# A change to a kernel

A Trainium2 kernel in raw Bass. Each change is traced through the code before it is run; then its result is given, and at the end why.

## The inputs

From the reference program:

~~~python
kernel_name = 'mk_prb_d2_jaxref_r8_741ee9'
~~~

The reference program's inputs, by name, type and shape:

~~~text
L0_attn_x: float32 [4, 1024, 128]
L0_attn_wq: float32 [128, 128]
L0_attn_bq: float32 [128]
L0_attn_wk: float32 [128, 128]
L0_attn_bk: float32 [128]
L0_attn_wv: float32 [128, 128]
L0_attn_bv: float32 [128]
L0_attn_wo: float32 [128, 128]
L0_attn_bo: float32 [128]
L0_ffn_router_w: float32 [7, 128]
L0_ffn_routing_bias: float32 [7]
L0_ffn_sw1: float32 [352, 128]
L0_ffn_sw2: float32 [128, 352]
L0_ffn_sw3: float32 [352, 128]
L0_ffn_ew1: float32 [7, 352, 128]
L0_ffn_ew2: float32 [7, 128, 352]
L0_ffn_ew3: float32 [7, 352, 128]
L1_attn_w_in: float32 [384, 128]
L1_attn_b_in: float32 [384]
L1_attn_w_out: float32 [128, 128]
L1_attn_b_out: float32 [128]
L1_ffn_theta: float32 [128, 128]
L1_ffn_phi: float32 [128, 128]
L1_ffn_theta_noise: float32 [128, 128]
L1_ffn_phi_noise: float32 [128, 128]
~~~

## The kernel

This version passes the check below. Parts that the changes do not touch are left out, as marked.

~~~python
from contextlib import ExitStack
import concourse.bass as bass
import numpy as np
from concourse import mybir
F32 = mybir.dt.float32
BF16 = mybir.dt.bfloat16
I32 = mybir.dt.int32
U32 = mybir.dt.uint32
ALU = mybir.AluOpType
ACT = mybir.ActivationFunctionType
AX = mybir.AxisListType.X
P = 128
B, N, D = 4, 1024, 128
H = 16
HD = D // H
NT = N // P
HEADS = B * H
GROUP = 4
GROUPS = HEADS // GROUP
PER_BATCH = H // GROUP
E, I = 7, 352
NE = E + 1
EPS = 1e-5
VW = HD + 1
CH = NT
CHG = GROUP * CH
PAIRS = [(a, b) for b in range(3) for a in range(3 - b)]
SUM_ROW = len(PAIRS) * HD
ROWS = SUM_ROW + 6
KROWS = 72
# ... lines 31 to 33 left out
JOBS = 6
SHARED = B * NT
FIRST_JOBS, LAST_JOBS = 3, 14
TILES = JOBS * (LAST_JOBS - FIRST_JOBS + 1)
# ... lines 38 to 50 left out
TWO_PI = [6.28125, 0.0019350051879882812, 3.0199159819e-07]
MAGIC = 12582912.0
HALVES = [slice(0, 512), slice(512, 1024)]
def bcast(ap, axis, n):
    return ap.unsqueeze(axis).to_broadcast([*ap.shape[:axis], n, *ap.shape[axis:]])
class Chain:
    def __init__(self, eng, sem, base=0):
        self.eng, self.sem, self.count = eng, sem, base
    def step(self, instruction):
        instruction.then_inc(self.sem, 1)
        self.count += 1
    def wait(self):
        self.eng.wait_ge(self.sem, self.count)
class Order:
    def __init__(self, full, free, tiles):
        self.full, self.free, self.tiles = full, free, tiles
# ... lines 67 to 71 left out
    def begin(self, pe, key, slot=None):
        if slot is None:
            slot, self.slot = self.slot, (self.slot + 1) % RING
        if self.turn[slot]:
            pe.wait_ge(self.free[slot], self.turn[slot])
        self.of[key] = (self.made, slot, self.turn[slot])
        self.made, self.turn[slot] = self.made + 1, self.turn[slot] + 1
        return self.tiles[slot]
    def filled(self, eng, key):
        made, slot, _ = self.of[key]
        eng.wait_ge(self.full, made + 1)
        return self.tiles[slot]
    def release(self, key):
        return self.free[self.of[key][1]]
    def emptied(self, eng, key):
        _, slot, turn = self.of[key]
        eng.wait_ge(self.free[slot], turn + 1)
# ... lines 89 to 92 left out
def build(nc, d):
    with ExitStack() as ctx, ExitStack() as scores_ctx, ExitStack() as room:
        left = lambda n, s, t=F32: ctx.enter_context(nc.sbuf_tensor(n, s, t))
        right = lambda n, s, t=F32: room.enter_context(nc.sbuf_tensor(n, s, t, side="right"))
        sem = lambda n: nc.alloc_semaphore(name=n)
# ... lines 98 to 106 left out
        fixed = packed("fixed", left)
        ident = fixed["ident"]
        LG, odds, WT = left("LG", [P, B * NT, E]), left("odds", [P, B * NT, E]), left("WT", [P, B * NT, 2])
        pos, expert = left("pos", [P, B * NT], U32), left("expert", [1, TILES], I32)
        flag, within, counted_in = left("flag", [1, 1], I32), left("within", [P, 4]), left("counted_in", [1, 1])
        ones_col, power, bq0s = left("ones_col", [P, 1]), left("power", [P, 1]), left("bq0s", [P, 1])
        stats, mv, rstd = left("stats", [P, NT, 6]), left("mv", [P, NT, 2]), left("rstd", [P, NT])
        stk0 = [left(f"stk0_{i}", [KROWS, 2, N], BF16) for i in range(2)]
# ... lines 115 to 122 left out
        S = [scores(f"scores{i}", [P, CH * N]) for i in range(GROUP - 1)]
        with ExitStack() as own:
            setup = lambda n, s, t=F32: own.enter_context(nc.sbuf_tensor(n, s, t))
            ang, noise, turns = (setup(n, [P, 2, D]) for n in ("ang", "noise", "turns"))
            limit = packed("limit", setup)
            cs0, masked, row_sums = setup("cs0", [P, 2 * D]), setup("masked", [P, 4 * D]), setup("row_sums", [P, 4])
# ... lines 129 to 131 left out
        with ExitStack() as own:
            late_room = lambda n, s, t=F32: own.enter_context(nc.sbuf_tensor(n, s, t))
            EX = [late_room(f"exp{i}", [P, 2, N]) for i in range(NT // 2)]
            X = [None] + [late_room(f"X{b}", [P, NT, D]) for b in range(1, B)]
# ... lines 136 to 138 left out
        early = packed("early", right)
        x0 = [right(f"x0_{i}", [P, NT, D]) for i in range(2)]
        xt0, qf0, kf0 = right("xt0", [P, N]), right("qf0", [P, N]), right("kf0", [P, N])
        qp0, kp0 = right("qp0", [P, 3, N], BF16), right("kp0", [P, 3, N], BF16)
        sq, sk = right("sq", [P, N]), right("sk", [P, N])
        sums, sump = right("sums", [64, N]), right("sump", [64, 3, N], BF16)
        vt = right("vt", [P, H, NT, VW])
# ... lines 146 to 155 left out
        cs = right("cs", [P, 2 * D])
# ... lines 157 to 159 left out
        qp1, kp1 = right("qp1", [P, 3, N], BF16), right("kp1", [P, 3, N], BF16)
        stk1 = [right(f"stk1_{i}", [KROWS, 2, N], BF16) for i in range(GROUP)]
# ... lines 162 to 164 left out
        ri = at[:, :, :].rearrange("p (t a) c -> p t a c", a=2)
        psum = lambda c, n, s: c.enter_context(nc.psum_tensor(n, s, F32))
        ring = [psum(ctx, f"ring{i}", [P, N]) for i in range(RING)]
        with ExitStack() as own:
# ... lines 169 to 176 stand in the diff
        dve_steps, held, flag_ready = sem("dve_steps"), sem("held"), sem("flag_ready")
        pool_steps = sem("pool_steps")
        ring_full = sem("ring_full")
        ring_free = [sem(f"ring_free{i}") for i in range(RING + 1)]
# ... lines 181 to 191 stand in the diff
            sem(n) for n in ("root_done", "exp_done", "pv_done", "ot_ready", "turned", "rden_ready", "att_ready",
                             "att_out"))
        router_in, clipped, odds_ready, chosen, routed, tok_in, placed = (
            sem("r_" + n) for n in ("router_in", "clipped", "odds_ready", "chosen", "routed", "tok_in", "placed"))
        w_in, w_rest, xj_in, h1_done, gate_done, tanh_done, part_done, hid_done, y_out, y_stored = (
            sem("j_" + n) for n in ("w_in", "w_rest", "xj_in", "h1_done", "gate_done", "tanh_done", "part_done",
                                    "hid_done", "y_out", "y_stored"))
        late_in, X_in, at_in, ysh_in, yro_in = (sem("b_" + n) for n in ("late_in", "X_in", "at_in", "ysh_in", "yro_in"))
        based, att_added, shared_added, routed_added, var1, std1, xn1_ready, biased = (
            sem("b_" + n) for n in ("based", "att_added", "shared_added", "routed_added", "var", "std", "xn", "biased"))
        q_split1, k_split1, q_stored1, k_stored1, v1_out, mixed, mag_half = (
            sem("b_" + n) for n in ("q_split", "k_split", "q_stored", "k_stored", "v", "mixed", "mag_half"))
        zeroed1, exp1_done, summed, inv_done, w_done, weighed = (
            sem("a1_" + n) for n in ("zeroed", "exp", "summed", "inv", "w", "weighed"))
        stk1_in = [sem(f"stk1_in{i}") for i in range(GROUP)]
        mag_root, mag_added, f_added, out_done = (sem("f_" + n) for n in ("mag_root", "mag_added", "added", "out"))
        g_in, g_s, g_copied, g_root, g_max, g_exp, g_turn, g_pt, g_pv, g_rd, g_att, g_out, g_slot = (
            sem("g_" + n) for n in ("in", "s", "copied", "root", "max", "exp", "turn", "pt", "pv", "rd", "att",
                                    "out", "slot"))
        g1_in, g1_s, g1_max, g1_neg, g1_exp, g1_free = (
            sem("g1_" + n) for n in ("in", "s", "max", "neg", "exp", "free"))
        Q, K = 0, 1
        first_order = Order(ring_full, ring_free, [*(r[:] for r in ring), aux[:]])
        rows_of = lambda name, lo, n: d[name][lo:lo + n, :].rearrange("(t p) c -> p t c", p=P)
        def load_tokens(sp, o, b):
            if b >= 2:
                sp.wait_ge(xg_stored, 16 * (b - 1))
                o.emptied(sp, ("turn0", b - 2))
            sp.dma_start(x0[b % 2][:, :, :], rows_of("x", b * N, N)).then_inc(x_in[b % 2], 16)
# ... lines 221 to 244 stand in the diff
            sp.wait_ge(sum_stored, 32 * (b + 1))
            sp.wait_ge(v_stored, 16 * (b + 1))
        def pe_turn0(pe, o, b):
            tile = o.begin(pe, ("turn0", b))
            for t in range(NT):
                pe.wait_ge(xn_ready, NT * b + t + 1)
                mm = nc.tensor.transpose(tile[:, t * P:(t + 1) * P], x0[b % 2][:, t, :], ident)
            mm.then_inc(ring_full, 1)
        def pe_project0(pe, o, b, name):
            tile = o.begin(pe, (name + "0", b))
            o.emptied(pe, ("turn0", b))
            for cols in HALVES:
                mm = nc.tensor.matmul(tile[:, cols], early["w" + name + "0"], xt0[:, cols], start=True, stop=True)
            mm.then_inc(ring_full, 1)
        def pe_value0(pe, o, b):
            tile = o.begin(pe, ("v0", b))
            for t in range(NT):
                mm = nc.tensor.matmul(tile[:, t * P:(t + 1) * P], xt0[:, t * P:(t + 1) * P], early["wv0"],
                                      start=True, stop=True)
            mm.then_inc(ring_full, 1)
        def pe_route0(pe, o, b):
            tile = o.begin(pe, ("route0", b))
            for t in range(NT):
                mm = nc.tensor.matmul(tile[:, t * 8:t * 8 + E], xt0[:, t * P:(t + 1) * P], early["rw"],
                                      start=True, stop=True)
            mm.then_inc(ring_full, 1)
        def pe_sums0(pe, o, b):
            tile = o.begin(pe, ("sums0", b))
            if b:
# ... lines 274 to 280 stand in the diff
            mm.then_inc(ring_full, 1)
        def dve_stats0(dve, chain, b, t):
            if t == 0:
                dve.wait_ge(x_in[b % 2], 16 * (b // 2 + 1))
                dve.wait_ge(xn_ready, NT * b)
            st = nc.vector.bn_stats(stats[:, t, :], x0[b % 2][:, t, :])
            if t == NT - 1:
                chain.step(st)
        def dve_variance(dve, chain, ready):
# ... lines 290 to 294 left out
            nc.vector.tensor_scalar(mv[:, :, 1], mv[:, :, 1], EPS, None, ALU.add).then_inc(ready, 1)
        def pool_deviation(pool, n, ready, done):
            pool.wait_ge(ready, n + 1)
            nc.gpsimd.tensor_tensor(rstd[:], mv[:, :, 1], power[:].to_broadcast([P, NT]), ALU.pow).then_inc(done, 1)
        def normalise0(eng, which, b):
            eng.wait_ge(std_ready, b + 1)
            for t in range(NT):
                which.tensor_scalar(x0[b % 2][:, t, :], x0[b % 2][:, t, :], mv[:, t, 0:1], rstd[:, t:t + 1],
                                    ALU.subtract, ALU.mult).then_inc(xn_ready, 1)
        def dve_keep_turned0(dve, o, b):
            tile = o.filled(dve, ("turn0", b))
            nc.vector.tensor_copy(xt0[:], tile).then_inc(o.release(("turn0", b)), 1)
        def dve_keep_q0(dve, o, b):
            tile = o.filled(dve, ("q0", b))
            dve.wait_ge(q_split, b)
            nc.vector.tensor_scalar(qf0[:], tile, -2.0, bq0s[:], ALU.mult, ALU.add).then_inc(o.release(("q0", b)), 1)
        def dve_keep_k0(dve, o, b):
            tile = o.filled(dve, ("k0", b))
            dve.wait_ge(k_split, b)
            nc.vector.tensor_scalar(kf0[:], tile, early["bk0"], None, ALU.add).then_inc(o.release(("k0", b)), 1)
        def dve_keep_v0(dve, o, b):
            tile = o.filled(dve, ("v0", b))
            dve.wait_ge(v_stored, 16 * b) if b else dve.wait_ge(filled_const, 3)
# ... lines 318 to 320 left out
            va.then_inc(o.release(("v0", b)), 1)
        def dve_keep_route0(dve, o, b):
            tile = o.filled(dve, ("route0", b))
            nc.vector.tensor_tensor(LG[:, b * NT:(b + 1) * NT, :], tile[:, 0:64].rearrange("p (t e) -> p t e", e=8)[:, :, 0:E],
                                    bcast(fixed["rb"], 1, NT), ALU.add).then_inc(o.release(("route0", b)), 1)
        def dve_keep_sums0(dve, o, b):
            tile = o.filled(dve, ("sums0", b))
            dve.wait_ge(sump_ready, b)
            nc.vector.tensor_copy(sums[:], tile[0:64, :]).then_inc(o.release(("sums0", b)), 1)
        def pool_split0(pool, chain, f, parts, done):
# ... lines 331 to 336 left out
            nc.gpsimd.tensor_tensor(parts[:, 2, :], f, parts[:, 1, :], ALU.subtract).then_inc(done, 1)
        def dve_split(dve, chain, f, parts, done):
# ... lines 339 to 344 left out
            nc.vector.tensor_tensor(parts[:, 2, :], f, parts[:, 1, :], ALU.subtract).then_inc(done, 1)
        def pool_qk0(pool, o, chain, b):
            o.emptied(pool, ("sums0", b - 1))
            o.emptied(pool, ("q0", b))
            nc.gpsimd.tensor_tensor(sq[:], qf0[:], qf0[:], ALU.mult)
            o.emptied(pool, ("k0", b))
            nc.gpsimd.tensor_tensor(sk[:], kf0[:], kf0[:], ALU.mult).then_inc(sq_ready, 1)
            pool.wait_ge(q_stored, 48 * b)
            pool_split0(pool, chain, qf0[:], qp0, q_split)
            pool.wait_ge(k_stored, 48 * b)
            pool_split0(pool, chain, kf0[:], kp0, k_split)
        def pool_sums0(pool, o, chain, b):
            o.emptied(pool, ("sums0", b))
# ... lines 358 to 401 stand in the diff
            sp.dma_start(stk0[slot][SUM_ROW:ROWS], d["sums0"][n]).then_inc(done, 16)
        def load_values(sp, n, place):
            sp.dma_start(val[place][:], d["v0"][n].rearrange("p (j w) -> p j w", w=VW)).then_inc(val_in[place], 16)
        def pe_scores0(pe, o, group, place, j):
# ... lines 406 to 408 left out
            tile = o.begin(pe, ("qk", group, place, j))
            for cols in HALVES:
                mm = nc.tensor.matmul(tile[:, cols], stk0[slot][:, K, j * P:(j + 1) * P], stk0[slot][:, Q, cols],
                                      start=True, stop=True)
            mm.then_inc(ring_full, 1)
        def pe_values0(pe, group, place, j):
            if j == 0:
# ... lines 416 to 420 left out
                else:
                    pe.wait_ge(filled_const, 2)
# ... lines 423 to 434 left out
        def dve_keep_distances(dve, o, group, place, j):
# ... lines 436 to 438 left out
            elif place == GROUP - 1 and j == 0:
                dve.wait_ge(cs_stored, 16)
                dve.wait_ge(ones_stored, 32)
            nc.vector.tensor_scalar(S[place][:, j * N:(j + 1) * N], tile, 1e-12, None,
                                    ALU.max).then_inc(o.release(("qk", group, place, j)), 1)
        def dve_take_out(dve, group, place):
            dve.wait_ge(pv_done, CHG * group + (place + 1) * CH)
            nc.vector.tensor_copy(ot[:], pvb[place % 2][:, 0:256]).then_inc(ot_ready, 1)
        def dve_divide(dve, group, place):
# ... lines 448 to 451 left out
            nc.vector.reciprocal(rden[:, place, :], t[:, :, HD]).then_inc(rden_ready, 1)
            dve.wait_ge(rden_ready, GROUP * group + place + 1)
            nc.vector.tensor_tensor(attg[:, :, place * HD:(place + 1) * HD], t[:, :, 0:HD],
                                    bcast(rden[:, place, :], 2, HD), ALU.mult).then_inc(att_ready, 1)
        def pool_store_out(pool, group):
            pool.wait_ge(att_ready, GROUP * (group + 1))
            for t in range(2):
                dst = d["att0"][group].rearrange("(c t p) w -> t p c w", c=4, t=2)[t]
                pool.dma_start(dst, attg[:, 4 * t:4 * t + 4, :]).then_inc(att_out, 16)
        def act_root(act, o, group, place):
            o.emptied(act, ("qk", group, place, CH - 1))
            nc.scalar.activation(S[place][:], S[place][:], ACT.Sqrt).then_inc(root_done, 1)
        def act_first_root(act, o, place):
            for j in range(1, CH, 2):
                o.emptied(act, ("qk", 0, place, j))
                part = S[place][:, (j - 1) * N:(j + 1) * N]
                root = nc.scalar.activation(part, part, ACT.Sqrt)
            root.then_inc(root_done, 1)
        def act_exp0(act, group, place):
            act.wait_ge(root_done, GROUP * group + place + 1)
            nc.scalar.activation(S[place][:], S[place][:], ACT.Exp, scale=-1.0).then_inc(exp_done, 1)
        def clear_places(sp):
            sp.wait_ge(filled_const, 1)
            for n in range(0, PLACES, NT):
                sp.dma_start(d["xg"][(SHARED + n) * P:(SHARED + n + NT) * P, :]
                             .rearrange("(p a t) c -> p a (t c)", p=P, t=2), bcast(zeros, 1, NT // 2)
                             ).then_inc(places_clear, 16)
# ... lines 479 to 481 left out
        def part(rows, *shape):
# ... lines 483 to 496 left out
        def act_odds(act):
            act.wait_ge(clipped, 1)
            nc.scalar.activation(pr, LG[:, :, :], ACT.Exp, scale=-1.0).then_inc(odds_ready, 1)
# ... lines 500 to 553 left out
        def dve_place(dve, o, chain):
            o.emptied(dve, ("rank", 0))
            step, now = 1, 0
            while step < TOK:
                src, dst = run[now], run[1 - now]
# ... lines 559 to 625 left out
        def load_jobs(sp, o, v):
# ... lines 627 to 630 left out
            first = (v - FIRST_JOBS) * JOBS
# ... lines 632 to 705 left out
        def pool_store_jobs(pool, o, v):
            o.emptied(pool, ("down", v))
            first = (v - FIRST_JOBS) * JOBS
# ... lines 709 to 760 left out
        def dve_add_shared(dve, o, b, t):
# ... lines 762 to 764 left out
            add = nc.vector.scalar_tensor_tensor(out=X[b][:, t, :], in0=ysh[:, t, :], scalar=WT[:, b * NT + t, 0:1],
# ... lines 766 to 768 left out
        def dve_add_routed(dve, b, t):
# ... lines 770 to 772 left out
            add = nc.vector.scalar_tensor_tensor(out=X[b][:, t, :], in0=yro[:, t, :], scalar=WT[:, b * NT + t, 1:2],
# ... lines 774 to 845 left out
        def dve_square_mix(dve, o, b, i):
            tile = o.filled(dve, ("mix", b, i))
            dve.wait_ge(mag_half, 2 * b + i)
            parts = tile.rearrange("p (t a c) -> p t a c", a=2, c=D)
# ... lines 850 to 894 left out
        def dve_weigh(dve, u, sums_ready, count):
            side, b = u % 2, u // PER_BATCH
# ... lines 897 to 941 left out
        def general0(eng, which):
# ... lines 943 to 946 left out
            with eng.Fori(0, GROUPS) as u:
                with eng.Fori(0, GROUP) as h:
                    n = u * GROUP + h
                    if which == "sp":
                        eng.wait_ge(g_att, NT * n + 1)
                        eng.wait_ge(zeroed, 2)
# ... lines 953 to 958 left out
                    if which == "pool":
                        eng.wait_ge(g_att, NT * (n + 1) + 1)
                        eng.dma_start(d["att0"][bass.ds(u, 1), :, bass.ds(h * HD, HD)]
                                      .rearrange("o (t p) w -> p (o t) w", p=P),
                                      attg[:, :, 0:HD]).then_inc(g_out, 16)
                        eng.wait_ge(g_out, 16 * (n + 1))
                        eng.sem_inc(g_slot, 1)
                    for i in range(NT) if which in ("pe", "act", "dve") else ():
# ... lines 967 to 985 left out
                        if which == "dve":
# ... lines 987 to 990 left out
                            nc.vector.tensor_reduce(mcol[:], S[0][:, 0:N], axis=AX, op=ALU.min).then_inc(g_max, 1)
                            eng.wait_ge(g_turn, k + 1)
                            nc.vector.tensor_copy(S[1][:, 0:N], ring[1][:]).then_inc(g_pt, 1)
                            eng.wait_ge(g_pv, k + 1)
                            nc.vector.reciprocal(rden[:, 0, 0:1], pvb[0][:, HD:VW]).then_inc(g_rd, 1)
# ... lines 996 to 998 left out
                            nc.vector.tensor_scalar(attg[:, i, 0:HD], pvb[0][:, 0:HD], rden[:, 0, 0:1], None,
                                                    ALU.mult).then_inc(g_att, 1)
                        if which == "act":
                            eng.wait_ge(g_copied, k + 1)
                            nc.scalar.activation(S[0][:, 0:N], S[0][:, 0:N], ACT.Sqrt).then_inc(g_root, 1)
                            eng.wait_ge(g_max, k + 1)
                            nc.scalar.activation(S[0][:, 0:N], S[0][:, 0:N], ACT.Exp, bias=mcol[:],
                                                 scale=-1.0).then_inc(g_exp, 1)
        def general1(eng, which, u):
            for h in range(GROUP):
# ... lines 1009 to 1014 left out
                for i in range(NT):
# ... lines 1016 to 1022 left out
                    if which == "dve":
# ... lines 1024 to 1026 left out
                        nc.vector.tensor_scalar(neg[:], top[:], -SCALE1, None, ALU.mult).then_inc(g1_neg, 1)
# ... lines 1028 to 1044 left out
        def by_guard(eng, general, fast):
            eng.wait_ge(flag_ready, 1)
            exceeded = eng.value_load(flag[0:1, 0:1], min_val=0, max_val=1)
            with eng.If(exceeded != 0):
# ... lines 1049 to 1075 stand in the diff
            def general(pe):
                o = general_order
                for b in range(1, B):
                    pe_turn0(pe, o, b)
                    for name in "qk":
                        pe_project0(pe, o, b, name)
                    pe_value0(pe, o, b)
                    pe_route0(pe, o, b)
                    pe_sums0(pe, o, b)
# ... lines 1085 to 1194 left out
            general_order, fast_order = o.again(), o.again()
            orders.extend([general_order, fast_order])
            by_guard(pe, general, fast)
        general_order, fast_order = orders
# ... lines 1199 to 1223 stand in the diff
                        load_tokens(sp, o, b)
                    store_tokens(sp, b)
                    store_prepared(sp, o, b)
                wait_prepared(sp, B - 1)
                sp.wait_ge(ones_stored, 32)
                sp.wait_ge(cs_stored, 16)
                sp.wait_ge(xg_stored, 16 * B)
                sp.wait_ge(places_clear, 16 * (PLACES // NT))
                general0(sp, "sp")
                load_shared_weights(sp)
                load_router(sp)
                load_own_tokens(sp)
                load_other_weights(sp)
                for v in range(FIRST_JOBS, LAST_JOBS + 1):
# ... lines 1238 to 1250 left out
                for b in range(B):
                    sp.wait_ge(mag_added, b + 1)
                    store_result(sp, b)
                sp.wait_ge(out_done, 16 * B)
# ... lines 1255 to 1270 stand in the diff
                        n = r * GROUP + place
                        if n + 2 < HEADS:
                            stack(n + 2)
# ... lines 1274 to 1279 stand in the diff
                            if r < B - 1:
                                store_tokens(sp, r + 1)
                                if r + 2 < B:
                                    load_tokens(sp, o, r + 2)
                            if r == FIRST_JOBS:
                                wait_prepared(sp, B - 1)
                                sp.wait_ge(xg_stored, 16 * B)
                                load_router(sp)
                                load_shared_weights(sp)
                                load_jobs(sp, o, r)
                                load_own_tokens(sp)
                            if FIRST_JOBS < r <= LAST_JOBS:
                                load_jobs(sp, o, r)
                            if r == FIRST_JOBS + 3:
                                load_other_weights(sp)
                            if r == LAST_JOBS + 1:
                                o.emptied(sp, ("up", LAST_JOBS, JOBS - 1))
# ... lines 1297 to 1307 left out
                for n in range(HEADS):
# ... lines 1309 to 1319 left out
                    if n + GROUP < HEADS:
                        if (n + GROUP) % H == 0:
# ... lines 1322 to 1326 left out
                o.emptied(sp, ("fwo", B - 1))
                store_result(sp, B - 1)
                sp.wait_ge(out_done, 16 * B)
# ... lines 1330 to 1339 stand in the diff
                for v in range(FIRST_JOBS, LAST_JOBS + 1):
                    act_tanh(act, general_order, v)
                act_magnitudes(act)
                for u in range(GROUPS):
                    general1(act, "act", u)
            def fast(act):
# ... lines 1346 to 1356 left out
                for n in range(HEADS):
                    if n == (B - 1) * H + MAG_HEAD:
                        act_magnitudes(act)
                    for i in range(NT):
                        act_exp1(act, o, n, i)
# ... lines 1362 to 1374 stand in the diff
                    pool_deviation(pool, b, var_ready, std_ready)
                    normalise0(pool, nc.gpsimd, b)
                    pool_qk0(pool, o, chain, b)
# ... lines 1378 to 1394 left out
            def fast(pool):
# ... lines 1396 to 1420 left out
                for b in range(1, B):
                    pool_base(pool, b)
                    pool_gather(pool, b)
                    pool_deviation(pool, b, var1, std1)
# ... lines 1425 to 1429 left out
                    pool_add_magnitudes(pool, o, b, b < B - 1)
            by_guard(pool, general, fast)
        @block.vector
# ... lines 1433 to 1476 stand in the diff
            chain.step(nc.vector.scalar_tensor_tensor(out=masked[:], in0=masked[:], scalar=-1.0, in1=masked[:],
                                                      op0=ALU.mult, op1=ALU.max))
            chain.wait()
            for i in range(4):
                piece = masked[:, i * P:(i + 1) * P]
                g = nc.vector.scalar_tensor_tensor(out=piece, in0=piece, scalar=1.0, in1=limit["heads"],
                                                   op0=ALU.mult, op1=ALU.mult, accum_out=row_sums[:, i:i + 1])
            chain.step(g)
            chain.wait()
            for layer in range(2):
                cols = slice(2 * layer, 2 * layer + 2)
# ... lines 1488 to 1493 stand in the diff
            first_order.emptied(dve, ("count", 0))
            chain.step(nc.vector.tensor_scalar(counted_in[:], counted_in[:], 4.0 * P - 0.5, None, ALU.is_lt))
            chain.wait()
            nc.vector.tensor_copy(flag[:], counted_in[:]).then_inc(flag_ready, 1)
            done = chain.count
            def prepare0(o, chain, b):
                for t in range(NT):
                    dve_stats0(dve, chain, b, t)
                dve_variance(dve, chain, var_ready)
# ... lines 1503 to 1527 left out
            def general(dve):
# ... lines 1529 to 1533 left out
                dve.wait_ge(cs_stored, 16)
# ... lines 1535 to 1683 left out
def kernel(L0_attn_x, L0_attn_wq, L0_attn_bq, L0_attn_wk, L0_attn_bk, L0_attn_wv, L0_attn_bv,
# ... lines 1685 to 1726 left out
    for pack, kinds in PACKS.items():
# ... lines 1728 to 1732 left out
    for layer in "01":
        d["stack" + layer] = nc.dram_tensor("stack" + layer, (HEADS * HD, len(PAIRS), 2, N), BF16,
                                            kind="Internal").ap()
    d["sums0"] = nc.dram_tensor("sum_rows0", (HEADS, 6, 2, N), BF16, kind="Internal").ap()
    for n in ("xg", "yg"):
        d[n] = nc.dram_tensor(n, (TILES * P, D), F32, kind="Internal").ap()
    d["cs"] = nc.dram_tensor("cs_rows", (P, 2 * D), F32, kind="Internal").ap()
    d["v0"] = nc.dram_tensor("v0", (HEADS, P, NT * VW), F32, kind="Internal").ap()
    d["att0"] = nc.dram_tensor("att0", (GROUPS, N, GROUP * HD), F32, kind="Internal").ap()
# ... lines 1742 to 1745 left out
~~~

## The check

Each version is built for the chip and then run in the instruction-level simulator with its race detector on. The run must end, and the outputs must be finite and agree with the reference within bounds. A version can fail by a data race, a semaphore race, a deadlock, NaN or inf, wrong values, a read of memory that it has not written, or a refusal by the build. The simulator fills memory that was never written with NaN and refuses most reads of bytes that still belong to an earlier tile. The race detector takes semaphore waits and drains, with what follows from them, as order. Queue order serves between TensorE's matmuls and transposes, except in the row-tile case below; on another engine it does not order a compute instruction's write after an earlier compute instruction's read, whatever the distance. It also counts as data races, when nothing orders them, two engines on one PSUM bank and 32-partition quadrant, reads included; two matmuls from different row tiles of one tiling mode into one bank and quadrant; and two Pool instructions in which different Q7 cores both read or both write the same 16 partitions, the cores being counted from each operand's start partition. A wait on an engine's compute instruction covers its earlier compute instructions. Most reads of SBUF or PSUM bytes last written under another tensor's name are refused, padding included.

## Change 1, to the kernel above

~~~diff
--- before.py
+++ after.py
@@ -169,8 +169,8 @@
             pvb = [psum(own, f"pvb{i}", [P, 512]) for i in range(2)]
         with ExitStack() as own:
             aux = psum(own, "aux", [P, N])
-        angles_in, early_in, fixed_in, limit_in, cs_stored = (
-            sem(n) for n in ("angles_in", "early_in", "fixed_in", "limit_in", "cs_stored"))
+        angles_in, early_in, fixed_in, limit_in, rows_in, cs_stored = (
+            sem(n) for n in ("angles_in", "early_in", "fixed_in", "limit_in", "rows_in", "cs_stored"))
         reduced, trig_done, filled_const, ones_made, ones_stored, places_clear, zeroed, scaled = (
             sem(n) for n in ("reduced", "trig_done", "filled_const", "ones_made", "ones_stored", "places_clear",
                              "zeroed", "scaled"))
@@ -181,11 +181,13 @@
         x_in = [sem(f"x_in{i}") for i in range(2)]
         var_ready, std_ready, xn_ready, xg_stored = (
             sem(n) for n in ("var_ready", "std_ready", "xn_ready", "xg_stored"))
-        qk_f, sq_ready, q_split, k_split, sump_ready = (
-            sem(n) for n in ("qk_f", "sq_ready", "q_split", "k_split", "sump_ready"))
+        sq_ready, q_split, k_split, sump_ready = (
+            sem(n) for n in ("sq_ready", "q_split", "k_split", "sump_ready"))
+        root_first, q_ready, k_ready, sk_ready, qr_ready, q_half, first_stored, ang_steps = (
+            sem(n) for n in ("root_first", "q_ready", "k_ready", "sk_ready", "qr_ready", "q_half", "first_stored",
+                             "ang_steps"))
         q_stored, k_stored, sum_stored, v_stored = (
             sem(n) for n in ("q_stored", "k_stored", "sum_stored", "v_stored"))
-        kr_ready, k_half = sem("kr_ready"), sem("k_half")
         stk_in = [sem(f"stk_in{i}") for i in range(2)]
         val_in = [sem(f"val_in{i}") for i in range(GROUP)]
         root_done, exp_done, pv_done, ot_ready, turned, rden_ready, att_ready, att_out = (
@@ -221,24 +223,27 @@
         def store_tokens(sp, b):
             sp.wait_ge(xn_ready, NT * (b + 1))
             sp.dma_start(rows_of("xg", b * N, N), x0[b % 2][:, :, :]).then_inc(xg_stored, 16)
-        def store_stack(sp, layer, side, parts, b, done):
-            dst = d[f"stack{layer}"][b * D:(b + 1) * D]
+        def store_stack(sp, layer, side, parts, b, done, lo=0, hi=P):
+            dst = d[f"stack{layer}"][b * D + lo:b * D + hi]
             for part in range(3):
                 n, r = 3 - part, PAIRS.index((0, part))
-                src = bcast(parts[:, part, :], 1, n) if side == Q else parts[:, 0:n, :]
+                src = bcast(parts[lo:hi, part, :], 1, n) if side == Q else parts[lo:hi, 0:n, :]
                 sp.dma_start(dst[:, r:r + n, side, :], src).then_inc(done, 16)
+        def store_sums(sp, b, done, lo=0, hi=H):
+            sum_rows = d["sums0"][b * H + lo:b * H + hi]
+            sp.dma_start(sum_rows[:, 0:3, 0, :], sump[lo:hi, :, :]).then_inc(done, 16)
+            sp.dma_start(sum_rows[:, 3:6, 1, :], sump[32 + lo:32 + hi, :, :]).then_inc(done, 16)
         def store_prepared(sp, o, b):
+            lo = GROUP if b == 0 else 0
             sp.wait_ge(q_split, b + 1)
-            store_stack(sp, 0, Q, qp0, b, q_stored)
+            store_stack(sp, 0, Q, qp0, b, q_stored, lo * HD)
             o.emptied(sp, ("v0", b))
             sp.dma_start(d["v0"][b * H:(b + 1) * H].rearrange("h p w -> p h w"),
                          vt[:].rearrange("p h t w -> p h (t w)")).then_inc(v_stored, 16)
             sp.wait_ge(k_split, b + 1)
-            store_stack(sp, 0, K, kp0, b, k_stored)
+            store_stack(sp, 0, K, kp0, b, k_stored, lo * HD)
             sp.wait_ge(sump_ready, b + 1)
-            sum_rows = d["sums0"][b * H:(b + 1) * H]
-            sp.dma_start(sum_rows[:, 0:3, 0, :], sump[0:H, :, :]).then_inc(sum_stored, 16)
-            sp.dma_start(sum_rows[:, 3:6, 1, :], sump[32:32 + H, :, :]).then_inc(sum_stored, 16)
+            store_sums(sp, b, sum_stored, lo)
         def wait_prepared(sp, b):
             sp.wait_ge(q_stored, 48 * (b + 1))
             sp.wait_ge(k_stored, 48 * (b + 1))
@@ -274,7 +279,7 @@
                 pe.wait_ge(sq_ready, b)
             else:
                 o.emptied(pe, ("q0", 0))
-                o.emptied(pe, ("k0", 0))
+                pe.wait_ge(sk_ready, 1)
             for cols in HALVES:
                 nc.tensor.matmul(tile[0:32, cols], early["blk"][:, 0:32], sq[:, cols], start=True, stop=True)
                 mm = nc.tensor.matmul(tile[32:64, cols], early["blk"][:, 32:64], sk[:, cols], start=True, stop=True)
@@ -358,44 +363,48 @@
             pool.wait_ge(sum_stored, 32 * b)
             pool_split0(pool, chain, sums[:], sump, sump_ready)
         def act_first(act, o):
+            act.wait_ge(var_ready, 1)
+            nc.scalar.activation(rstd[:], mv[:, :, 1], ACT.Sqrt).then_inc(root_first, 1)
             tile = o.filled(act, ("turn0", 0))
-            for i, cols in enumerate(HALVES):
+            for cols in HALVES:
                 cp = nc.scalar.activation(xt0[:, cols], tile[:, cols], ACT.Copy)
             cp.then_inc(o.release(("turn0", 0)), 1)
             act.wait_ge(scaled, 1)
             tile = o.filled(act, ("q0", 0))
             nc.scalar.activation(qf0[:], tile, ACT.Identity, bias=bq0s[:], scale=-2.0)
-            nc.scalar.activation(qp0[:, 0, :], tile, ACT.Identity, bias=bq0s[:], scale=-2.0).then_inc(qk_f, 1)
+            nc.scalar.activation(qp0[:, 0, :], tile, ACT.Identity, bias=bq0s[:], scale=-2.0).then_inc(q_ready, 1)
             nc.scalar.activation(sq[:], tile, ACT.Square, bias=bq0s[:], scale=-2.0).then_inc(o.release(("q0", 0)), 1)
-            tile = o.filled(act, ("k0", 0))
-            nc.scalar.activation(kf0[:], tile, ACT.Identity, bias=early["bk0"])
-            nc.scalar.activation(kp0[:, 0, :], tile, ACT.Identity, bias=early["bk0"]).then_inc(qk_f, 1)
-            nc.scalar.activation(sk[:], tile, ACT.Square, bias=early["bk0"]).then_inc(o.release(("k0", 0)), 1)
-            act.wait_ge(kr_ready, 1)
-            nc.scalar.activation(kp0[:, 1, :], kf0[:], ACT.Copy).then_inc(k_half, 1)
+            act.wait_ge(k_ready, 1)
+            nc.scalar.activation(sk[:], kf0[:], ACT.Square).then_inc(sk_ready, 1)
+            act.wait_ge(qr_ready, 1)
+            nc.scalar.activation(qp0[:, 1, :], qf0[:], ACT.Copy).then_inc(q_half, 1)
             tile = o.filled(act, ("sums0", 0))
-            nc.scalar.activation(sums[:], tile[0:64, :], ACT.Copy)
-            nc.scalar.activation(sump[:, 0, :], tile[0:64, :], ACT.Copy).then_inc(o.release(("sums0", 0)), 1)
+            nc.scalar.activation(sump[:, 0, :], tile[0:64, :], ACT.Copy)
+            nc.scalar.activation(sums[:], tile[0:64, :], ACT.Copy).then_inc(o.release(("sums0", 0)), 1)
         def pool_first(pool):
-            pool.wait_ge(qk_f, 2)
-            nc.gpsimd.tensor_tensor(kf0[:], kf0[:], kp0[:, 0, :], ALU.subtract).then_inc(kr_ready, 1)
-            pool.wait_ge(k_half, 1)
-            nc.gpsimd.tensor_tensor(kp0[:, 2, :], kf0[:], kp0[:, 1, :], ALU.subtract).then_inc(k_split, 1)
+            pool.wait_ge(q_ready, 1)
+            nc.gpsimd.tensor_tensor(qf0[:], qf0[:], qp0[:, 0, :], ALU.subtract).then_inc(qr_ready, 1)
+            pool.wait_ge(q_half, 1)
+            nc.gpsimd.tensor_tensor(qp0[:, 2, :], qf0[:], qp0[:, 1, :], ALU.subtract).then_inc(q_split, 1)
         def dve_first(dve, o, chain):
+            tile = o.filled(dve, ("k0", 0))
+            nc.vector.tensor_scalar(kf0[:], tile, early["bk0"], None, ALU.add).then_inc(k_ready, 1)
+            nc.vector.tensor_scalar(kp0[:, 0, :], tile, early["bk0"], None, ALU.add).then_inc(o.release(("k0", 0)), 1)
+            o.emptied(dve, ("k0", 0))
+            dve.wait_ge(sk_ready, 1)
+            chain.step(nc.vector.tensor_tensor(kf0[:], kf0[:], kp0[:, 0, :], ALU.subtract))
+            chain.wait()
+            chain.step(nc.vector.tensor_copy(kp0[:, 1, :], kf0[:]))
+            chain.wait()
+            nc.vector.tensor_tensor(kp0[:, 2, :], kf0[:], kp0[:, 1, :], ALU.subtract).then_inc(k_split, 1)
+            o.emptied(dve, ("sums0", 0))
+            chain.step(nc.vector.tensor_tensor(sums[:], sums[:], sump[:, 0, :], ALU.subtract))
+            chain.wait()
+            chain.step(nc.vector.tensor_copy(sump[:, 1, :], sums[:]))
+            chain.wait()
+            nc.vector.tensor_tensor(sump[:, 2, :], sums[:], sump[:, 1, :], ALU.subtract).then_inc(sump_ready, 1)
             dve_keep_v0(dve, o, 0)
             dve_keep_route0(dve, o, 0)
-            dve.wait_ge(qk_f, 1)
-            chain.step(nc.vector.tensor_tensor(qf0[:], qf0[:], qp0[:, 0, :], ALU.subtract))
-            chain.wait()
-            chain.step(nc.vector.tensor_copy(qp0[:, 1, :], qf0[:]))
-            chain.wait()
-            nc.vector.tensor_tensor(qp0[:, 2, :], qf0[:], qp0[:, 1, :], ALU.subtract).then_inc(q_split, 1)
-            o.emptied(dve, ("sums0", 0))
-            chain.step(nc.vector.tensor_tensor(sums[:], sums[:], sump[:, 0, :], ALU.subtract))
-            chain.wait()
-            chain.step(nc.vector.tensor_copy(sump[:, 1, :], sums[:]))
-            chain.wait()
-            nc.vector.tensor_tensor(sump[:, 2, :], sums[:], sump[:, 1, :], ALU.subtract).then_inc(sump_ready, 1)
         def load_stack0(sp, n, slot, done):
             sp.dma_start(stk0[slot][0:SUM_ROW], d["stack0"][n * HD:(n + 1) * HD].rearrange("e r s t -> (e r) s t")
                          ).then_inc(done, 16)
@@ -1049,27 +1058,49 @@
                 general(eng)
             with eng.Else():
                 fast(eng)
+        def reduce_angles(pool):
+            steps = Chain(pool, ang_steps)
+            pool.wait_ge(angles_in, 64)
+            steps.step(nc.gpsimd.tensor_tensor(ang[:, :, :], ang[:, :, :], noise[:, :, :], ALU.add))
+            steps.wait()
+            for i, quarter in ((0, 0.25), (1, 0.0)):
+                steps.step(nc.gpsimd.tensor_scalar(turns[:, i, :], ang[:, i, :],
+                                                   float(1 / (2 * np.pi)), quarter, ALU.mult, ALU.add))
+            steps.wait()
+            steps.step(nc.gpsimd.tensor_scalar(turns[:, :, :], turns[:, :, :], MAGIC, None, ALU.add))
+            steps.wait()
+            steps.step(nc.gpsimd.tensor_scalar(turns[:, :, :], turns[:, :, :], MAGIC, None, ALU.subtract))
+            steps.wait()
+            for size in TWO_PI:
+                steps.step(nc.gpsimd.tensor_scalar(noise[:, :, :], turns[:, :, :], -size, None, ALU.mult))
+                steps.wait()
+                steps.step(nc.gpsimd.tensor_tensor(ang[:, :, :], ang[:, :, :], noise[:, :, :], ALU.add))
+                steps.wait()
+            steps.step(nc.gpsimd.tensor_scalar(ang[:, 0, :], ang[:, 0, :], float(np.pi / 2), None, ALU.add))
+            steps.wait()
+            nc.gpsimd.tensor_scalar(ang[:, :, :], ang[:, :, :], 3.1415925, -3.1415925, ALU.min, ALU.max
+                                    ).then_inc(reduced, 1)
         orders = []
         block = ctx.enter_context(nc.Block())
         @block.tensor
         def _(pe):
             o = first_order
-            pe.wait_ge(fixed_in, 32)
-            pe.wait_ge(early_in, 32)
-            pe_turn0(pe, o, 0)
-            pe_project0(pe, o, 0, "q")
-            pe_project0(pe, o, 0, "k")
-            pe_value0(pe, o, 0)
-            pe_route0(pe, o, 0)
-            pe_sums0(pe, o, 0)
-            tile = o.begin(pe, ("gram", 0))
+            pe.wait_ge(early_in, 16)
             pe.wait_ge(limit_in, 32)
             pe.wait_ge(held, 1)
+            tile = o.begin(pe, ("gram", 0))
             for i, w in enumerate((early["wq0"], early["wk0"], limit["gq1"], limit["gk1"])):
                 cols, b = slice(i * P, (i + 1) * P), limit["biases"][0:1, i * P:(i + 1) * P]
                 nc.tensor.matmul(tile[:, cols], w, w, start=True, stop=False)
                 mm = nc.tensor.matmul(tile[:, cols], b, b, start=False, stop=True)
             mm.then_inc(ring_full, 1)
+            pe.wait_ge(fixed_in, 16)
+            pe_turn0(pe, o, 0)
+            pe_project0(pe, o, 0, "q")
+            pe_project0(pe, o, 0, "k")
+            pe_value0(pe, o, 0)
+            pe_sums0(pe, o, 0)
+            pe_route0(pe, o, 0)
             tile = o.begin(pe, ("count", 0))
             pe.wait_ge(held, 2)
             nc.tensor.matmul(tile[0:1, 0:4], ones_col[:], within[:], start=True, stop=True).then_inc(ring_full, 1)
@@ -1199,25 +1230,24 @@
         @block.sync
         def _(sp):
             load_tokens(sp, first_order, 0)
-            for name, done in (("fixed", fixed_in), ("early", early_in), ("limit", limit_in)):
-                pack = {"fixed": fixed, "early": early, "limit": limit}[name]
-                sp.dma_start(pack["full"][:], d[name + "_full"]).then_inc(done, 16)
-                rows = pack["rows"]
-                sp.dma_start(rows[:], d[name + "_rows"].to_broadcast([P, rows.shape[1]])).then_inc(done, 16)
-            for i, (a, b) in enumerate((("theta", "theta_noise"), ("phi", "phi_noise"))):
-                sp.dma_start(ang[:, i, :], d[a]).then_inc(angles_in, 16)
-                sp.dma_start(noise[:, i, :], d[b]).then_inc(angles_in, 16)
+            sp.dma_start(early["full"][:], d["early_full"]).then_inc(early_in, 16)
+            sp.dma_start(limit["full"][:], d["limit_full"]).then_inc(limit_in, 16)
+            sp.dma_start(limit["rows"][0:1, :], d["limit_rows"]).then_inc(limit_in, 16)
+            sp.dma_start(fixed["full"][:], d["fixed_full"]).then_inc(fixed_in, 16)
             load_tokens(sp, first_order, 1)
-            store_tokens(sp, 0)
             sp.wait_ge(ones_made, 1)
             for side, row in ((0, 0), (1, 3)):
                 sp.dma_start(d["sums0"][:, row:row + 3, 1 - side, :],
                              ones_rows[:].rearrange("n (r t) -> n r t", r=3)).then_inc(ones_stored, 16)
-            sp.wait_ge(trig_done, 1)
-            sp.dma_start(d["cs"], cs0[:]).then_inc(cs_stored, 16)
-            store_prepared(sp, first_order, 0)
+            sp.wait_ge(k_split, 1)
+            store_stack(sp, 0, K, kp0, 0, first_stored, 0, GROUP * HD)
+            sp.wait_ge(sump_ready, 1)
+            store_sums(sp, 0, first_stored, 0, GROUP)
             def general(sp):
                 o = general_order
+                sp.wait_ge(first_stored, 128)
+                store_tokens(sp, 0)
+                store_prepared(sp, o, 0)
                 clear_places(sp)
                 for b in range(1, B):
                     if b > 1:
@@ -1255,16 +1285,15 @@
             def fast(sp):
                 o = fast_order
                 def stack(n):
-                    if n % H == 0:
+                    if n == GROUP or n % H == 0 and n:
                         wait_prepared(sp, n // H)
                     load_stack0(sp, n, n % 2, stk_in[n % 2])
                 sp.wait_ge(zeroed, 2)
                 sp.wait_ge(ones_stored, 32)
+                sp.wait_ge(first_stored, 128)
                 stack(0)
                 stack(1)
-                for place in range(GROUP):
-                    load_values(sp, place, place)
-                clear_places(sp)
+                store_prepared(sp, o, 0)
                 for r in range(GROUPS):
                     for place in range(GROUP):
                         o.filled(sp, ("qk", r, place, CH - 1))
@@ -1274,6 +1303,13 @@
                         if r:
                             sp.wait_ge(pv_done, CHG * (r - 1) + (place + 1) * CH)
                             load_values(sp, n, place)
+                        if place == 0 and r == 0:
+                            sp.wait_ge(v_stored, 16)
+                            for first in range(GROUP):
+                                load_values(sp, first, first)
+                            store_tokens(sp, 0)
+                        if place == 1 and r == 0:
+                            clear_places(sp)
                         if place == 0 and 1 <= r < B:
                             store_prepared(sp, o, r)
                         if place == 1:
@@ -1330,10 +1366,14 @@
             by_guard(sp, general, fast)
         @block.scalar
         def _(act):
+            for i, (a, b) in enumerate((("theta", "theta_noise"), ("phi", "phi_noise"))):
+                act.dma_start(ang[:, i, :], d[a]).then_inc(angles_in, 16)
+                act.dma_start(noise[:, i, :], d[b]).then_inc(angles_in, 16)
+            act_first(act, first_order)
+            act.wait_ge(q_split, 1)
+            store_stack(act, 0, Q, qp0, 0, first_stored, 0, GROUP * HD)
             act.wait_ge(reduced, 1)
             nc.scalar.activation(cs0[:].rearrange("p (a c) -> p a c", a=2), ang[:, :, :], ACT.Sin).then_inc(trig_done, 1)
-            act.wait_ge(early_in, 32)
-            act_first(act, first_order)
             def general(act):
                 general0(act, "act")
                 act_odds(act)
@@ -1362,13 +1402,19 @@
             by_guard(act, general, fast)
         @block.gpsimd
         def _(pool):
-            chain = Chain(pool, pool_steps)
+            rows = early["rows"]
+            pool.dma_start(rows[:], d["early_rows"].to_broadcast([P, rows.shape[1]])).then_inc(rows_in, 16)
+            rows = fixed["rows"]
+            pool.dma_start(rows[:], d["fixed_rows"].to_broadcast([P, rows.shape[1]])).then_inc(rows_in, 16)
             nc.gpsimd.memset(power[:], -0.5).then_inc(pool_steps, 1)
-            chain.count = 1
             nc.gpsimd.memset(ones_rows[:], 1.0).then_inc(ones_made, 1)
-            chain.wait()
-            pool_deviation(pool, 0, var_ready, std_ready)
+            for i in range(2):
+                nc.gpsimd.memset(stk0[i][:].rearrange("r s t -> r (s t)").bitcast(F32), 0.0).then_inc(zeroed, 1)
+            pool.wait_ge(pool_steps, 1)
             pool_first(pool)
+            reduce_angles(pool)
+            pool.wait_ge(trig_done, 1)
+            pool.dma_start(d["cs"], cs0[:]).then_inc(cs_stored, 16)
             def general(pool):
                 o, chain = general_order, Chain(pool, pool_steps, 1)
                 for b in range(1, B):
@@ -1433,44 +1479,22 @@
         def _(dve):
             chain = Chain(dve, dve_steps)
             nc.vector.memset(ones_col[:], 1.0)
+            nc.vector.memset(expert[:], 0)
             nc.vector.memset(zeros, 0.0).then_inc(filled_const, 1)
+            for i in range(2):
+                nc.vector.memset(pvb[i][:], 0.0)
+            nc.vector.memset(vt[:].rearrange("p h t w -> p (h t) w")[:, :, HD], 1.0).then_inc(filled_const, 2)
             for t in range(NT):
                 dve_stats0(dve, chain, 0, t)
             dve_variance(dve, chain, var_ready)
-            dve.wait_ge(angles_in, 64)
-            chain.step(nc.vector.tensor_tensor(ang[:, :, :], ang[:, :, :], noise[:, :, :], ALU.add))
-            chain.wait()
-            for i, quarter in ((0, 0.25), (1, 0.0)):
-                chain.step(nc.vector.tensor_scalar(turns[:, i, :], ang[:, i, :],
-                                                   float(1 / (2 * np.pi)), quarter, ALU.mult, ALU.add))
-            chain.wait()
-            normalise0(dve, nc.vector, 0)
-            chain.step(nc.vector.tensor_scalar(turns[:, :, :], turns[:, :, :], MAGIC, None, ALU.add))
-            chain.wait()
-            chain.step(nc.vector.tensor_scalar(turns[:, :, :], turns[:, :, :], MAGIC, None, ALU.subtract))
-            chain.wait()
-            for size in TWO_PI:
-                chain.step(nc.vector.scalar_tensor_tensor(
-                    out=ang[:, :, :], in0=turns[:, :, :], scalar=-size, in1=ang[:, :, :],
-                    op0=ALU.mult, op1=ALU.add))
-                chain.wait()
-            chain.step(nc.vector.tensor_scalar(ang[:, 0, :], ang[:, 0, :], float(np.pi / 2), None, ALU.add))
-            chain.wait()
-            nc.vector.tensor_scalar(ang[:, :, :], ang[:, :, :], 3.1415925, -3.1415925,
-                                    ALU.min, ALU.max).then_inc(reduced, 1)
-            dve.wait_ge(early_in, 32)
-            nc.vector.tensor_scalar(bq0s[:], early["bq0"], -2.0, None, ALU.mult).then_inc(scaled, 1)
-            dve.wait_ge(scaled, 1)
-            for i in range(2):
-                nc.vector.memset(pvb[i][:], 0.0)
-            nc.vector.memset(vt[:].rearrange("p h t w -> p (h t) w")[:, :, HD], 1.0).then_inc(filled_const, 2)
-            for i in range(2):
-                nc.vector.memset(stk0[i][:].rearrange("r s t -> r (s t)").bitcast(F32), 0.0).then_inc(zeroed, 1)
-            nc.vector.memset(expert[:], 0).then_inc(zeroed, 1)
             dve.wait_ge(limit_in, 32)
             biases = limit["biases"][0:1, :]
             nc.vector.tensor_scalar(biases, biases, 0.25, None, ALU.mult).then_inc(held, 1)
-            dve_first(dve, first_order, chain)
+            dve.wait_ge(root_first, 1)
+            nc.vector.reciprocal(rstd[:], rstd[:]).then_inc(std_ready, 1)
+            normalise0(dve, nc.vector, 0)
+            dve.wait_ge(early_in, 16)
+            nc.vector.tensor_scalar(bq0s[:], early["bq0"], -2.0, None, ALU.mult).then_inc(scaled, 1)
             tile = first_order.filled(dve, ("gram", 0))
             nc.vector.tensor_copy(masked[:], tile[:, 0:4 * P]).then_inc(first_order.release(("gram", 0)), 1)
             first_order.emptied(dve, ("gram", 0))
@@ -1488,6 +1512,8 @@
                 fits = nc.vector.tensor_scalar(within[:, cols], row_sums[:, cols], GRAM, LIMITS[layer], ALU.mult,
                                                ALU.is_le)
             fits.then_inc(held, 1)
+            dve.wait_ge(rows_in, 32)
+            dve_first(dve, first_order, chain)
             tile = first_order.filled(dve, ("count", 0))
             nc.vector.tensor_reduce(counted_in[:], tile[0:1, 0:4], axis=AX, op=ALU.add
                                     ).then_inc(first_order.release(("count", 0)), 1)
~~~

### Trace

1. The diff in order.
- Semaphores: `rows_in` is added, `qk_f`, `kr_ready` and `k_half` go, eight come in.
- `store_stack` takes `lo`, `hi`; `store_sums` is new; `store_prepared` starts at head 4 for b=0.
- `pe_sums0` waits `sk_ready`.
- `act_first`, `pool_first`, `dve_first`: rstd root on ACT, q split on Pool, k split on DVE; `kf0`, `kp0`, `qf0`, `qp0`, `sq`, `sk`, `sums`, `sump`.
- `reduce_angles` on Pool: `ang`, `noise`, `turns`.
- PE: gram goes first, sums before route.
- SP: loads split by pack, early stores of heads 0 to 3, values, tokens and `clear_places` later.
- ACT: angle loads, Q store. Pool: row loads, `stk0` memsets, cs store. DVE: memsets moved, reciprocal, `dve_first` late.

2. Loads. Does each reader wait for the right pack? `early_in` now gets 16 (full) and PE and DVE wait 16; `limit_in` gets 32 from two loads, waited at 32; `fixed_in` gets 16, PE waits 16. Row packs give `rows_in` 32, which DVE waits before `dve_first`, where `fixed["rb"]` is read. `bq0` is read after `early_in` 16 only. With the PACKS table left out, whether it is in the full or the row pack is unseen; a per-partition value fits the full pack. `limit["rows"]` is loaded in partition 0 only, and the printed read is `limit["biases"][0:1, ...]`. Later row users on other engines come after `flag_ready`, which DVE raises after `rows_in`. Closed on printed lines.

3. Normalisation. DVE: `var_ready` 1, then ACT writes `rstd` by Sqrt and raises `root_first`; DVE waits it, takes the reciprocal in place, raises `std_ready`; `normalise0` waits `std_ready` 1. EPS is already added before `var_ready`. The in-place write of `x0` follows the bn_stats reads through the chain and those waits. At b=1 the Pool's `pow` needs `var_ready` 2, a DVE instruction after the b=0 normalise, so the old `rstd` readers are covered. Good.

4. Ring deadlock? RING is left out; eight PSUM banks, with two banks per ring tile and two for `pvb`, give three slots. PE begins: gram s0, turn0 s1, q0 s2, k0 s0, v0 s1, sums0 s2, route0 s0, count s1. k0 needs gram's release: DVE copies gram after normalise and `scaled`; gram itself needs from DVE `held` 1 only. v0 needs turn0's release by ACT, sums0 needs q0's by ACT, route0 needs k0's by DVE, count needs v0's by DVE. DVE order: gram, held 2, k0, `sk_ready`, sums0, v0, route0, count. ACT order: root, turn0, q0, `k_ready`, `qr_ready`, sums0. Pool: `q_ready`, `q_half`. ACT waits `k_ready`, which DVE raises after gram and k0; DVE waits `sk_ready`, which ACT raises without needing anything later from DVE. Sums0 on PE needs v0 begun (ACT's turn0 release) and `sk_ready`. No cycle. The number of tiles is eight as before, so the slot after `count` is unchanged for `again()`.

5. The q split. ACT writes `qf0`, then `qp0[:,0]` with `q_ready`; that wait covers `qf0`. Pool subtracts in place, `qr_ready`; ACT copies to `qp0[:,1]`, `q_half`; Pool writes `qp0[:,2]`, `q_split` 1. ACT then waits `q_split` 1 before its DMA, so all three parts have landed. Closed.

6. The k split. DVE writes `kf0` (`k_ready`) and `kp0[:,0]` (release). ACT reads `kf0` into `sk`. Could the in-place subtraction overtake that read? `dve.wait_ge(sk_ready, 1)` precedes it. The steps that follow wait on the chain. PSUM: k0's banks are read by DVE alone, q0's by ACT alone, sums0's by ACT alone. No bank is shared.

7. Sums. ACT writes `sump[:,0]`, then `sums` with the release; DVE waits emptied, subtracts, copies, subtracts. SP waits `sump_ready` 1 before `store_sums`. Closed.

8. Early stores. `first_stored`: K three DMAs 48, sums two 32, Q three 48, total 128; both branches wait the full 128, so mixing cannot matter. Rows: HD = 8, heads 0 to 3 are partitions 0 to 31; `store_prepared(…, 0)` covers 32 to 127 and heads 4 to 15; later b use lo=0. At b=1 Pool rewrites `qp0` after `q_stored` 48. Does that cover ACT's store? SP waited `first_stored` 128 before issuing those DMAs, so yes; `k_stored` and `sum_stored` likewise. `stack(0)` to `stack(3)` need only the first rows; n=4 waits `wait_prepared(0)`, issued earlier; n=16, 32 and 48 wait as before.

9. `store_prepared(sp, o, 0)` uses `fast_order` with key `("v0", 0)`. `again()` is left out, but `pool_qk0` at b=1 already uses `("sums0", 0)` through the later order, so keys are carried. SP at r=0, place 0 waits for group 0's scores, for `v_stored` 16 from its own store and, in `store_tokens`, for `xn_ready`, and the `r`-lag in `pv_done` shows values run a group later, so the late `load_values` makes no cycle.

10. Tokens. `store_tokens(0)` now comes at r=0, place 0; `store_tokens(1)` at place 1, then `load_tokens(2)` waits `xg_stored` 16. The order of the two stores on SP's queue before that wait is the same pair as earlier. The Trainium skill warns that two in-flight DMAs on one semaphore can mix their counts. Was the old code any safer? Between its two stores no SP line waited `xg_stored`, so the shape of this hazard is not introduced here; the change only narrows the distance between them. In the fast path, places 0 and 1 are separated by a whole head's scores, yet nothing formally orders them. A small doubt remains.

11. Angles on Pool. `angles_in` 64 from four ACT DMAs; each step waits; `noise` is rewritten only after the add that read it. `turns` halves step twice, then wait. Every operand starts at partition 0, so cores keep their own partitions; all are SBUF. ACT's Sin waits `reduced`, Pool waits `trig_done`, `cs_stored` follows. The place-3 distances wait `cs_stored` 16, covering Pool's and ACT's accesses to the overlaid setup buffers.

12. Memsets. `zeroed` now reaches 2 from Pool, and printed waits ask 2; `expert` lost its increment, and a hidden wait for 3 is not visible. `filled_const` still goes 1, 3. `pool_steps` stays 1, matching `Chain(pool, pool_steps, 1)`. `clear_places` is later; the owner of `zeros` and the other engines' waits on `places_clear` are left out.

13. Weighing: the riskiest new access is the b=1 overwrite of `qp0` and `kp0` against the early stores, closed by SP's `first_stored` 128 ahead of `store_prepared`. Remaining doubt rests on step 10 and left-out lines. The forecast is a pass.

Verdict before the run: it passes the check (chance of passing: 71 in 100).

### Result

The version failed with a semaphore race.

~~~text
SemaphoreRace: SP (I-14248) waits for semaphore $128 xg_stored >= 16, which can be met by SP (I-14235) (incremented it to 16) and also by SP (I-14246) (incremented it to 32): on hardware the wait may pass after either.
~~~

## Trying a fix

Step 10 found it: I-14235 and I-14246 are SP's `store_tokens` for b=0 and b=1, raising `xg_stored` to 16 and 32; I-14248 is the wait in `load_tokens(2)`. Waiting inside `store_tokens` serves both branches, since `general` issues the same pair.

~~~diff
--- before.py
+++ after.py
@@ -223,4 +223,6 @@
         def store_tokens(sp, b):
             sp.wait_ge(xn_ready, NT * (b + 1))
+            if b:
+                sp.wait_ge(xg_stored, 16 * b)
             sp.dma_start(rows_of("xg", b * N, N), x0[b % 2][:, :, :]).then_inc(xg_stored, 16)
         def store_stack(sp, layer, side, parts, b, done, lo=0, hi=P):
~~~

Before store b exactly b stores have been issued, so the wait for 16 * b has one way to be met, and each later increment follows those counted by `load_tokens`. The awaited stores are already on their way, so no deadlock arises, and no total changes. The remaining risk is a second fault behind this one: late token and value traffic, `zeroed` without its third increment, and buffers whose layout is left out. Chance of passing: 77 in 100.

The patched version passed the check.

The pass confirms that waiting for the earlier token store before issuing the next removes the reported race. This cures the fault, and the moved stores of the change stay. Given up is the overlap of consecutive token stores, though they read different `x0` buffers. Both branches call `store_tokens`, but the branch that ran is not printed, so the other is not proven; the patched version was not run on a chip.

## Why change 1 failed

The rule: an increment that a `>=` wait did not count, but that could meet it in place of one it counted, is safe only if ordered after the wait or after the increments it counted. Store 1's increment was ordered after neither: SP issued store 1 before the wait in `load_tokens(2)`, and nothing made it follow the completion of store 0.

The wait can pass early on a chip too: by the Trainium skill's DMA page, the increments of two DMAs in flight on one semaphore can fill a count before the first DMA has landed. Within one ring a later packet's write comes after an earlier packet's read, but nothing is ordered across engines. New tokens could therefore overwrite `x0[0]` while store 0 still reads it only where the store and the load handle the same bytes on different engines, and how these two DMAs are split is not printed.

The trace in hindsight. Step 10 stood on the right pair, with the right skill rule, then dismissed it: "the shape of this hazard is not introduced here; the change only narrows the distance between them." It looked only for an old wait on `xg_stored` itself.

The passing kernel issued `store_tokens(sp, 0)` ahead of `store_prepared(sp, first_order, 0)`, whose q, k and v stores span 128 partitions and so use 16 engines. By the DMA page, each engine's semaphore write lands only after its earlier writes, so `wait_prepared(sp, 0)` in `stack(0)`, which in `fast` came before store 1, likely covered store 0 as well.

The diff issues store 0 after those DMAs in `fast`, so a wait on them no longer proves anything about it. It also changes `if n % H == 0:` to `if n == GROUP or n % H == 0 and n:`, which puts the next such wait at `stack(4)`, in place 2, after the racing wait. Both lines are printed.

Step 13 then named the `qp0` and `kp0` overwrite as the riskiest access, although the open race was in step 10.

To carry over. When a change moves a DMA that shares a counting semaphore, or a wait near it, list the waits that used to stand between it and the next DMA on that semaphore, including waits on other DMAs. Check that the next DMA's increment still comes after the wait that does not count it, or after the increments which that wait counts.
